# A change to a kernel

A Trainium2 kernel in raw Bass. Each change is traced through the code before it is run; then its result is given, and at the end why.

## The inputs

From the reference program:

~~~python
kernel_name = 'mk_cond_resid_d1_seqx_r2_8d1098'
_drawn_inputs = setup_inputs
def setup_inputs(seed: int=0):
    np.random.seed(seed)
    _w = jnp.asarray
    def _rec_inputs():
        import jax
        import jax.numpy as jnp
        _rk = jax.random.key(seed)
        x = -0.0003929 + 0.9999 * jax.random.normal(jax.random.fold_in(_rk, 1), (64, 128, 2048), jnp.float32)
        _lenS = 128 - jax.random.randint(jax.random.fold_in(_rk, 7), (64,), 0, max(1, 128 // 4) + 1, jnp.int32)
        _lenS2 = 128 - jax.random.randint(jax.random.fold_in(_rk, 8), (64,), 0, max(1, 128 // 4) + 1, jnp.int32)
        itok_B_8_3872 = jax.random.randint(jax.random.fold_in(_rk, 11), (64,), 8, 3873, jnp.int32)
        return (x, itok_B_8_3872)
    x, itok_B_8_3872 = _rec_inputs()
    def _L0_cond_setup():
        import math
        import jax, jax.numpy as jnp
        import numpy as np
        H, N, B, L = (128, 64, 16, 2048)
        DT_MIN, DT_MAX = (0.001, 0.1)
        def _get_kernel(log_dt, C, log_A_real, A_imag, length):
            Cc = C[..., 0] + 1j * C[..., 1]
            dt = jnp.exp(log_dt)
            A = -jnp.exp(log_A_real) + 1j * A_imag
            dtA = A * dt[:, None]
            P = dtA[:, :, None] * jnp.arange(length, dtype=jnp.float32)
            Cs = Cc * (jnp.exp(dtA) - 1.0) / A
            K = 2.0 * jnp.einsum('hn,hnl->hl', Cs, jnp.exp(P)).real
            return K
        key = jax.random.key(seed)
        ks = jax.random.split(key, 6)
        u = jax.random.normal(ks[0], (B, H, L), dtype=jnp.float32)
        length = jax.random.randint(ks[1], (B,), 0, L)
        log_dt = jax.random.uniform(ks[2], (H,), dtype=jnp.float32) * (math.log(DT_MAX) - math.log(DT_MIN)) + math.log(DT_MIN)
        C = jax.random.normal(ks[3], (H, N, 2), dtype=jnp.float32)
        log_A_real = jnp.log(0.5 * jnp.ones((H, N), dtype=jnp.float32))
        A_imag = math.pi * jnp.broadcast_to(jnp.arange(N, dtype=jnp.float32), (H, N))
        D = jax.random.normal(ks[4], (H,), dtype=jnp.float32)
        return {'u': u, 'length': length, 'log_dt': log_dt, 'C': C, 'log_A_real': log_A_real, 'A_imag': A_imag, 'D': D}
    _L0_cond_all = _L0_cond_setup()
    _L0_cond_in = {k: v for k, v in _L0_cond_all.items() if k in ('log_dt', 'C', 'log_A_real', 'A_imag', 'D')}
    del _L0_cond_all
    return {'x': x, 'itok_B_8_3872': itok_B_8_3872, 'L0_cond_log_dt': _L0_cond_in['log_dt'], 'L0_cond_C': _L0_cond_in['C'], 'L0_cond_log_A_real': _L0_cond_in['log_A_real'], 'L0_cond_A_imag': _L0_cond_in['A_imag'], 'L0_cond_D': _L0_cond_in['D']}
def setup_inputs(seed=0):
    import zlib
    import numpy as np
    out = dict(_drawn_inputs(seed))
    spreads = {'L0_cond_log_A_real': (-0.6931471824645996, 0.2)}
    factors = {}
    for name, (base, spread) in spreads.items():
        noise = np.random.default_rng([zlib.crc32(name.encode()), seed]).standard_normal(out[name].shape)
        drawn = base * np.exp(spread * noise) if base else spread * noise
        out[name] = jnp.asarray(drawn.astype(out[name].dtype))
    for name, factor in factors.items():
        out[name] = (out[name] * factor).astype(out[name].dtype)
    return out
~~~

## The kernel

This version passes the check below. Parts that the changes do not touch are left out, as marked.

~~~python
import math
from contextlib import ExitStack
import concourse.bass as bass
from concourse import mybir
ALU = mybir.AluOpType
ACT = mybir.ActivationFunctionType
F32 = mybir.dt.float32
F32R = mybir.dt.float32r
I32 = mybir.dt.int32
B, H, L, N = 64, 128, 2048, 64
P = 128
BLK = 128
CHUNK = 2 * BLK
HALF = L // 2
CPH = HALF // CHUNK
NC = 2 * CPH
SQ = 16
SLOTS = 6
GROUPS = H // SLOTS
KROW = 384
PAD = BLK - 1
POWERS = [2 ** k for k in range(11)]
NPOW = len(POWERS)
# ... lines 24 to 29 stand in the diff
STEPS = [("R", 0), ("R", 1),
         ("B1", 12), ("B2", 12), ("X1", 12), ("X2", 12), ("Y1", 12), ("Y2", 12),
         ("B1", 8), ("B2", 8), ("X1", 8), ("X2", 8), ("Y1", 8), ("Y2", 8),
         ("Y1", 0), ("Y1", 4), ("Y2", 0), ("Y2", 4),
# ... lines 34 to 40 left out
WARM, WARM_K = 16, 6
ROUND = 1.5 * 2.0 ** 23
def s4d_kernel(nc, x, length, log_dt, C, log_A_real, A_imag, D, out):
    ctx = ExitStack()
    with ctx:
        def sb(name, shape, dt=F32):
            return ctx.enter_context(nc.sbuf_tensor(name, shape, dt))
        def sem(name):
            return ctx.enter_context(nc.semaphore(name))
        krows = nc.dram_tensor("krows", [H, KROW], F32)
# ... lines 51 to 53 left out
        dvec = sb("dvec", [P, SQ])
        pw = sb("pw", [P, NPOW])
# ... lines 56 to 59 left out
        wide = sb("wide", [P, 3 * NPOW * N])
        em1 = sb("em1", [P, N])
        small = sb("small", [P, 7, N])
        lre_flat = sb("lre", [P, NPOW * N])
        lim_flat = sb("lim", [P, NPOW * N])
        NXY = sb("NXY", [P, SQ, 2, 3, N])
        mag_flat = sb("mag", [P, NPOW * N])
        NR = sb("NR", [P, 2, 3, 2, N])
        sgn = sb("sgn", [P, 2])
        ksb = sb("ksb", [P, SQ, P])
        ident = sb("ident", [P, P])
        W1 = sb("W1", [P, 2, H, SQ])
        W2 = sb("W2", [P, 2, SQ, H])
        B1 = sb("B1", [P, H, SQ])
        B2 = sb("B2", [P, H, SQ])
        q1 = sb("q1", [P, NPOW * N])
        q2 = sb("q2", [P, NPOW * N])
# ... lines 77 to 83 stand in the diff
        xs = [xall[:, i, :] for i in range(SLOTS)]
        room = sb("room", [P, 8, NC * B])
        uhi = [sb(f"uhi{i}", [P, NC * B], F32R) for i in range(3)]
        ulo = [sb(f"ulo{i}", [P, NC * B], F32R) for i in range(3)]
        uod = [sb("uod0", [P, NC * B]), room[:, 4], sb("uod2", [P, NC * B])]
        turned = [room[:, 2 + i, 0:EVERY].rearrange("p (j b) -> p j b", b=B) for i in range(2)]
        mid = [sb(f"mid{i}", [P, 3, B]) for i in range(2)]
        zhi = [sb(f"zhi{i}", [P, NC * B], F32R) for i in range(2)]
        zlo = [sb(f"zlo{i}", [P, NC * B], F32R) for i in range(2)]
# ... lines 93 to 95 left out
        tw1, tw2 = (room[:, i].rearrange("p (a b c) -> p a b c", a=2, b=SQ) for i in (5, 6))
        pf = [sb("pf0", [P, 2, CHUNK]), room[:, 7].rearrange("p (a q) -> p a q", a=2)]
        fhi = [sb(f"fhi{i}", [P, CHUNK], F32R) for i in range(2)]
        flo = [sb(f"flo{i}", [P, CHUNK], F32R) for i in range(2)]
        traw = [sb(f"traw{i}", [P, CHUNK]) for i in range(2)]
        thi = [sb(f"thi{i}", [P, CHUNK], F32R) for i in range(2)]
        tlo = [sb(f"tlo{i}", [P, CHUNK], F32R) for i in range(2)]
        npn = NPOW * N
# ... lines 104 to 106 left out
        lre = view(lre_flat[:])
        NB = room[:].rearrange("p s t -> p (s t)").rearrange("p (i c n) -> p i c n", i=SQ, n=N)
        mag = view(mag_flat[:])
        sn, sh = (view(ksb[:].rearrange("p g t -> p (g t)"), q * npn) for q in range(2))
        cs = view(wide, npn)
        bsel = NXY[:].rearrange("p i t c n -> p (i t c n)")[:, 0:H * SQ].rearrange("p (h i) -> p h i", i=SQ)
        nb_temps = [xall[:, 4 + q // 2, q % 2 * (HALF // 2):(q % 2 + 1) * (HALF // 2)] for q in range(4)]
        ang, lim = view(wide), view(lim_flat[:])
# ... lines 115 to 117 left out
        xt = [bank("xt_even"), bank("xt_odd")]
        vb = [bank(f"v{i}") for i in range(2)]
        yb = [[bank(f"y{i}{k}") for k in range(2)] for i in range(2)]
        pro = [vb[0], vb[1], yb[0][0], yb[0][1], yb[1][0]]
        k_banks = [vb[1], yb[0][0], yb[1][0], yb[0][0], yb[1][0]]
        b0 = yb[1][1][:, CHUNK:CHUNK + 2 * SQ].rearrange("p (w b) -> p w b", w=2)
        turns = yb[1][1][:, 0:2 * 4 * N].rearrange("p (c k n) -> p c k n", c=2, n=N)
        l1r, norm, g_re, g_im, t1, t2, t3 = (small[:, i, :] for i in range(7))
# ... lines 126 to 137 left out
        s_lam = sem("s_lam")
        s_ex0 = sem("s_ex0")
        s_norm = sem("s_norm")
# ... lines 141 to 159 left out
        s_xini = sem("s_xini")
# ... lines 161 to 171 left out
        s_x = [sem(f"s_x{i}") for i in range(SLOTS)]
        s_out = [sem(f"s_out{i}") for i in range(SLOTS)]
# ... lines 174 to 189 left out
        s_y = sem("s_y")
        s_uhi = sem("s_uhi")
        s_ulo = sem("s_ulo")
        s_uod = sem("s_uod")
        s_zhi = sem("s_zhi")
        s_zlo = sem("s_zlo")
# ... lines 196 to 202 left out
        s_pred = sem("s_pred")
        s_pf = sem("s_pf")
        x_v = x.rearrange("b h (m f t) -> h f b m t", f=2, t=CHUNK)
        o_v = out.rearrange("b h (m f t) -> h f b m t", f=2, t=CHUNK)
# ... lines 207 to 220 left out
        def chan(g, j):
            return g * SLOTS + j
        def chunks(t):
            return t[:, 0:NC * B].rearrange("p (c b) -> p c b", b=B)
        def exists(g, j, d):
            return not isinstance(g, int) or 0 <= chan(g, j) + d < H
        def level(eng, link, table, turn, temps, k):
            m = 2 ** k
            old, new = slice(SQ - m, SQ), slice(SQ - 2 * m, SQ - m)
# ... lines 230 to 237 left out
            eng.tensor_tensor(rc, re, c, ALU.mult)
            eng.tensor_tensor(is_, im, s, ALU.mult)
            eng.tensor_tensor(rs, re, s, ALU.mult)
            link(eng.tensor_tensor(ic, im, c, ALU.mult))
            eng.tensor_tensor(re_new, rc, is_, ALU.subtract)
            return eng.tensor_tensor(im_new, rs, ic, ALU.add)
        def filled(eng, t):
            eng.wait_ge(s_fill[t % BANKS], t // BANKS + 1)
        def four(t):
            name, i = STEPS[t]
            if name == "R":
                return pro[t % BANKS][:, 0:3 * H].rearrange("p (k h) -> p k h", h=H)
            if name in ROWS:
                return pro[t % BANKS][:].rearrange("p (h i) -> p h i", i=4)
            return pro[t % BANKS][:].rearrange("p (i h) -> p i h", h=H)
# ... lines 253 to 257 left out
                return {"B1": B1[:], "B2": B2[:], "X1": W1[:, 0], "Y1": W1[:, 1]}[name][:, :, i:i + 4]
            return W2[:, 1 if name == "Y2" else 0, i:i + 4, :]
        def sign(t):
            return {("R", 1): sgn[:, 1:2]}.get(STEPS[t], sgn[:, 0:1] if STEPS[t][0] in SIGNED else None)
# ... lines 262 to 267 stand in the diff
        block = ctx.enter_context(nc.Block())
        @block.sync
        def _(sp):
            sp.dma_start(prm[:, 0:1], log_dt.rearrange("(h a) -> h a", a=1)).then_inc(s_prm, 16)
            sp.dma_start(prm[:, 1:1 + N], log_A_real).then_inc(s_prm, 16)
            sp.dma_start(cin[:], C.rearrange("h n c -> h (n c)")).then_inc(s_ca, 16)
            sp.dma_start(aim[:], A_imag).then_inc(s_ca, 16)
            for f in range(2):
                sp.dma_start(ilen[f * B:(f + 1) * B, :], length.rearrange("(b a) -> b a", a=1)).then_inc(s_len, 16)
            def load_x(g, j):
# ... lines 278 to 287 stand in the diff
                sp.dma_start(traw[j % 2][:], src).then_inc(s_t[j % 2], 16)
            def store_k(c, g, done):
                dst = bass.AP(krows.ap().tensor, (8 * g[0] + c) * KROW, [[SQ, SQ], [8 * KROW, len(g)], [1, SQ]])
                sp.dma_start(dst, ksb[c * SQ:(c + 1) * SQ, g[0]:g[-1] + 1, c * SQ:(c + 1) * SQ]).then_inc(done, 16)
            for j in range(4):
                load_x(0, j)
            sp.wait_ge(s_pool0, 1)
            sp.dma_start(dvec[SQ - 1:P:SQ, :], D.rearrange("(g c) -> c g", c=8),
                         allow_slow_non_contiguous=True).then_inc(s_d, 16)
            sp.dma_start(krows.ap()[:, CHUNK:CHUNK + PAD], zpad[:]).then_inc(s_kz, 16)
            sp.wait_ge(s_nb, 3)
            for j in range(4, SLOTS):
                load_x(0, j)
            sp.wait_ge(s_kfin, 1)
            for c in range(2):
                store_k(c, range(0, 1), s_kd_first)
            sp.wait_ge(s_kz, 16)
            sp.wait_ge(s_kd_first, 16 * 2)
            for j in range(2):
                load_t(0, j)
            tables_placed(sp)
            sp.dma_start(bsel[0:N], B1[0:N]).then_inc(s_bsel, 16)
            sp.dma_start(bsel[N:P], B2[N:P]).then_inc(s_bsel, 16)
            for c in range(2, 8):
                store_k(c, range(0, 1), s_kd_eight)
            sp.wait_ge(s_kd_eight, 16 * 6)
            def slot(g, j):
                h = chan(g, j)
                start = isinstance(g, int) and g == 0
                early = isinstance(g, int) and g < 2
                if exists(g, j, 3) and not (start and j + 3 < SLOTS):
                    if exists(g, j, -3):
                        sp.wait_ge(s_out[(j + 3) % SLOTS], 32 * on(g, j, 3)[0])
                    load_x(*on(g, j, 3))
                if early and 2 <= h <= 5:
                    sp.wait_ge(s_kfin, 2)
                    for c in range(2 * h - 4, 2 * h - 2):
                        store_k(c, range(1, 5), s_kd_next)
                if early and h == 6:
                    sp.wait_ge(s_kd_next, 16 * 8)
                if early and 6 <= h <= 9:
                    sp.wait_ge(s_kfin, 3)
                    for c in range(2 * h - 12, 2 * h - 10):
                        store_k(c, range(5, SQ), s_kd_rest)
                if early and h == 10:
                    sp.wait_ge(s_kd_rest, 16 * 8)
                if exists(g, j, 2):
                    sp.wait_ge(s_intra, h + 1)
                    load_t(*on(g, j, 2))
                if exists(g, j, -1):
# ... lines 338 to 349 stand in the diff
            def link(ins):
                done[0] += 1
                ins.then_inc(s_gp, 1)
                pool.wait_ge(s_gp, done[0])
# ... lines 354 to 357 left out
            link(pool.iota(mask[0:B, :], pattern=[[2 * CHUNK, CPH], [1, CHUNK]], base=0, channel_multiplier=0))
            link(pool.iota(mask[B:P, :], pattern=[[2 * CHUNK, CPH], [1, CHUNK]], base=CHUNK, channel_multiplier=0))
# ... lines 360 to 364 left out
            for k in range(NPOW):
# ... lines 366 to 369 left out
            pool.wait_ge(s_ex0, 1)
            pool.wait_ge(s_ca, 16 * 2)
            c_re = cin[:].rearrange("p (n c) -> p c n", c=2)[:, 0, :]
# ... lines 373 to 380 stand in the diff
            link(pool.tensor_tensor(t3, c_im, ar, ALU.mult))
            link(pool.tensor_tensor(g_im, c_re, ai, ALU.mult))
            link(pool.tensor_tensor(g_im, g_im, t3, ALU.add))
# ... lines 384 to 386 left out
            pool.tensor_scalar(dvec[:], dvec[:], 1.0, None, ALU.add).then_inc(s_d, 1)
            pool.wait_ge(s_norm, 2)
            pool.tensor_tensor(g_re, g_re, norm, ALU.mult).then_inc(s_g, 1)
            pool.tensor_tensor(g_im, g_im, norm, ALU.mult).then_inc(s_g, 1)
            pool.memset(NB[:, SQ - 1, 1, :], 1.0)
            link(pool.memset(NB[:, SQ - 1, 2, :], 0.0))
            pool.wait_ge(s_lam, 1)
            fine = [(lre[:, k], lim[:, k]) for k in range(4)]
# ... lines 395 to 400 left out
            late = slice(0, SQ // 2)
# ... lines 402 to 404 left out
            pool.tensor_copy(NXY[:, late, 0, 2, :], NXY[:, late, 0, 0, :]).then_inc(s_xdup, 1)
            for n in range(2):
                part = mask[:, n * 512:(n + 1) * 512]
                pool.tensor_scalar(part, part, flen[:, 0:1], None, ALU.is_lt).then_inc(s_mask, 1)
            tables_placed(pool)
            def f_low(g, j):
                pool.wait_ge(s_fhi, chan(g, j) + 1)
                if exists(g, j, -2):
                    pool.wait_ge(s_y, 2 * chan(g, j) - 2)
                pool.tensor_tensor(flo[j % 2][:], pf[j % 2][:, 1, ::-1], fhi[j % 2][:].bitcast(F32),
                                   ALU.subtract).then_inc(s_flo, 1)
            def t_low(g, j):
                pool.wait_ge(s_thi, chan(g, j) + 1)
                pool.tensor_tensor(tlo[j % 2][:], traw[j % 2][:, ::-1], thi[j % 2][:].bitcast(F32),
                                   ALU.subtract).then_inc(s_tlo, 1)
            def channel(g, j):
# ... lines 421 to 429 left out
                if exists(g, j, -2):
                    f_low(*on(g, j, -2))
                    if not exists(g, j, -3):
# ... lines 433 to 438 left out
                if exists(g, j, -2) and exists(g, j, -3):
                    t_low(*on(g, j, -2))
            groups(pool, lambda g, j: channel(g, j) if exists(g, j, -1) else None)
            for h in (H - 2, H - 1):
                f_low(h // SLOTS, h % SLOTS)
                t_low(h // SLOTS, h % SLOTS)
        @block.scalar
        def _(act):
            def copy(dst, src):
                return act.activation(dst, src, ACT.Copy)
            def x_high(g, j):
                act.wait_ge(s_tr, 2 * chan(g, j) + 1)
                copy(uhi[j % 3][:], xt[0][:]).then_inc(s_uhi, 1)
            def x_odd(g, j):
                act.wait_ge(s_tr, 2 * chan(g, j) + 2)
                copy(uod[j % 3][:], xt[1][:]).then_inc(s_uod, 1)
# ... lines 455 to 464 left out
            act.wait_ge(s_angles, 1)
            flat = ang.rearrange("p k n -> p (k n)")
            act.activation(q1[:], flat, ACT.Identity, bias=rnd[:, 0:1],
# ... lines 468 to 475 stand in the diff
            act.activation(sn_flat, flat, ACT.Sin).then_inc(s_sin, 1)
            act.wait_ge(s_sin, 1)
            act.activation(sh_flat, sh_flat, ACT.Square, scale=math.sqrt(2.0)).then_inc(s_sin, 1)
            act.wait_ge(s_sin, 3)
# ... lines 480 to 489 stand in the diff
            def take(first, last):
                for t in range(STEPS.index(first), STEPS.index(last) + 1):
                    if t not in BY_VECTOR:
                        filled(act, t)
                        if sign(t) is None:
                            copy(place(t), four(t)).then_inc(s_free[t % BANKS], 1)
                        else:
                            act.activation(place(t), four(t), ACT.Copy, scale=sign(t)).then_inc(s_free[t % BANKS], 1)
            def double_b(i):
                copy(NB[:, i, 0::3, :], NB[:, i, 1:3, :]).then_inc(s_bdup, 1)
            def double_xy(i, table):
                copy(NXY[:, i, table, 2, :], NXY[:, i, table, 0, :]).then_inc(s_xydup, 1)
            take(("R", 0), ("R", 1))
            both = slice(0, 2)
            act.wait_ge(s_nb, 1)
            double_b(slice(12, 16))
            act.wait_ge(s_nxy, 1)
            double_xy(slice(12, 16), both)
# ... lines 508 to 510 left out
            double_b(slice(8, 12))
            take(("X2", 12), ("Y2", 12))
            act.wait_ge(s_nxy, 2)
            double_xy(slice(8, 12), both)
            take(("B1", 8), ("Y1", 8))
            act.wait_ge(s_nxy, 3)
            double_xy(slice(0, SQ // 2), 1)
# ... lines 518 to 521 left out
            copy(b0[:, 0], B1[:, 0, :])
            copy(b0[:, 1], B2[:, 0, :]).then_inc(s_b0, 1)
# ... lines 524 to 527 left out
            copy(k_all, k_bank).then_inc(s_kz0, 1)
            act.wait_ge(s_kz0, 1)
            at_zero = [t.rearrange("p g (c i) -> p g c i", i=SQ)[:, 0, :, SQ - 1] for t in (k_all, k_bank)]
            act.activation(at_zero[0], at_zero[1], ACT.Identity, bias=dvec[:, 0:1]).then_inc(s_kfin, 1)
            def k_copy(k):
                act.wait_ge(s_kfill, k + 1)
                copy(*k_part(k)).then_inc(s_ksb, 1)
            def e_high(g, j):
                act.wait_ge(s_et, chan(g, j) + 1)
                copy(ehi[j % 2][:], e_bank(j)[:, 0:P]).then_inc(s_ehi, 1)
            def e_odd(g, j):
                copy(eod[j % 2][:], e_bank(j)[:, P:2 * P]).then_inc(s_eod, 1)
            def f_high(g, j):
                if exists(g, j, -1):
                    act.wait_ge(s_pf, chan(g, j))
                else:
                    act.wait_ge(s_pf0, 2)
                if exists(g, j, -2):
                    act.wait_ge(s_y, 2 * chan(g, j) - 2)
                copy(fhi[j % 2][:], pf[j % 2][:, 1, ::-1]).then_inc(s_fhi, 1)
            def t_high(g, j):
                act.wait_ge(s_t[j % 2], 16 * (chan(g, 0) // 2 + j // 2 + 1))
                copy(thi[j % 2][:], traw[j % 2][:, ::-1]).then_inc(s_thi, 1)
            def turned_halves(dst, src):
                copy(dst[0:N], src[N:P])
                return copy(dst[N:P], src[0:N])
            def turn_odds(g, j):
                act.wait_ge(s_in, chan(g, j) + 1)
                turned_halves(turned[j % 2][:, 0:3], chunks(vb[j % 2])[:, 1:6:2]).then_inc(s_turn1, 1)
            def turn_pairs(g, j):
                act.wait_ge(s_pairs, chan(g, j) + 1)
                turned_halves(turned[j % 2][:, 3:5], chunks(vb[j % 2])[:, 2:5:2]).then_inc(s_turn2, 1)
            def turn_evens(g, j):
                act.wait_ge(s_evens, chan(g, j) + 1)
                turned_halves(turned[j % 2][:, 0:3], chunks(vb[j % 2])[:, 2:7:2]).then_inc(s_turn4, 1)
            def z_high(g, j):
                act.wait_ge(s_states, chan(g, j) + 1)
                copy(zhi[j % 2][:, B:], vb[j % 2][:, B:NC * B]).then_inc(s_zhi, 1)
            def slot(g, j):
# ... lines 567 to 578 stand in the diff
                        k_copy(j)
                    t_high(*one)
                if has0:
                    z_high(*here)
                if has2 and has0:
                    x_high(*two)
                    e_high(*two)
                    e_odd(*two)
                if has1:
                    turn_pairs(*one)
# ... lines 589 to 594 stand in the diff
            x_odd(0, 1)
            turn_odds(0, 0)
            e_high(0, 1)
            e_odd(0, 1)
            f_high(0, 0)
            turn_pairs(0, 0)
# ... lines 601 to 606 stand in the diff
            def link(ins):
                done[0] += 1
                ins.then_inc(s_dve, 1)
                dve.wait_ge(s_dve, done[0])
            def less(dst, src, high):
                return dve.tensor_tensor(dst, src, high.bitcast(F32), ALU.subtract)
            def x_low(g, j):
                dve.wait_ge(s_uhi, chan(g, j) + 1)
                return less(ulo[j % 3][:], xt[0][:], uhi[j % 3][:]).then_inc(s_ulo, 1)
# ... lines 616 to 618 left out
            def reduced(step, k, r, src):
                if step == 0:
                    return dve.tensor_scalar(r, src, -87.0, 87.0, ALU.max, ALU.min)
                if step == 1:
                    return dve.tensor_scalar(k, r, LOG2E, ROUND, ALU.mult, ALU.add)
                if step == 2:
                    return dve.tensor_scalar(k, k, ROUND, None, ALU.subtract)
                part = LN2A if step == 3 else LN2B
                return dve.scalar_tensor_tensor(out=r, in0=k, scalar=-part, in1=r, op0=ALU.mult, op1=ALU.add)
            def series(q, k, r, two_k):
                dve.tensor_scalar(two_k.bitcast(I32), k, 127.0, float(2 ** 23), ALU.add, ALU.mult)
                link(dve.tensor_scalar(q, r, 1.0 / math.factorial(7), None, ALU.mult))
                for d in range(6, 0, -1):
                    link(dve.scalar_tensor_tensor(out=q, in0=q, scalar=1.0 / math.factorial(d), in1=r,
                                                  op0=ALU.add, op1=ALU.mult))
            def times_two_k(dst, q, two_k):
                return dve.scalar_tensor_tensor(out=dst, in0=q, scalar=1.0, in1=two_k, op0=ALU.add, op1=ALU.mult)
# ... lines 636 to 647 left out
            k, r, q, src = whole[:, 0:n], q2[:, 0:n], q3[:, 0:n], arg[:, 0:NEXP, :].rearrange("p k n -> p (k n)")
            dve.wait_ge(s_arg, NEXP)
            reduced(0, k, r, src).then_inc(s_round, 1)
            dve.wait_ge(s_pool0, 1)
# ... lines 652 to 657 stand in the diff
            link(reduced(4, k, r, src))
            dve.tensor_scalar(k.bitcast(I32), k, 127.0, float(2 ** 23), ALU.add, ALU.mult)
            link(dve.tensor_scalar(q, r, 1.0 / math.factorial(7), None, ALU.mult))
            for d in (6, 5):
                link(dve.scalar_tensor_tensor(out=q, in0=q, scalar=1.0 / math.factorial(d), in1=r,
                                              op0=ALU.add, op1=ALU.mult))
# ... lines 664 to 666 left out
            for part in (c1, 2 * math.pi - c1):
                link(dve.scalar_tensor_tensor(out=flat, in0=q1[:], scalar=-part, in1=flat, op0=ALU.mult, op1=ALU.add))
            dve.tensor_scalar(flat, flat, 3.1415925, -3.1415925, ALU.min, ALU.max).then_inc(s_ang, 1)
            for d in range(4, 0, -1):
                link(dve.scalar_tensor_tensor(out=q, in0=q, scalar=1.0 / math.factorial(d), in1=r,
                                              op0=ALU.add, op1=ALU.mult))
            link(times_two_k(mag[:, 0:NPOW:STRIDE, :], q.rearrange("p (k n) -> p k n", n=N),
                             k.rearrange("p (k n) -> p k n", n=N)))
            dve.tensor_tensor(em1[:], q[:, 0:N], k[:, 0:N], ALU.mult)
            for d in range(1, STRIDE):
                new = mag[:, d:NPOW:STRIDE, :]
# ... lines 678 to 703 stand in the diff
                return NXY[:, i, :, c, :]
            def y_table(i, c):
                return NXY[:, i, 1, c, :]
# ... lines 707 to 715 stand in the diff
            dve.wait_ge(s_nxy, 2)
            level(dve, link, y_table, coarse[3], temps, 3).then_inc(s_nxy, 1)
            dve.wait_ge(s_nxy, 3)
            level(dve, link, x_table, coarse[3], temps, 3).then_inc(s_nxy, 1)
            for k in range(2):
                dve.memset(zhi[k][:, 0:B].bitcast(F32), 0.0)
                dve.memset(zlo[k][:, 0:B].bitcast(F32), 0.0)
# ... lines 723 to 728 left out
            def add_d(g):
                k0 = ksb[:, g, :].rearrange("p g (c i) -> p g c i", i=SQ)[:, :, :, SQ - 1]
                d0 = dvec[:, g].unsqueeze(2).broadcast_to([P, g.stop - g.start, 8])
                dve.wait_ge(s_d, 17)
                dve.tensor_tensor(k0, k0, d0, ALU.add).then_inc(s_kfin, 1)
            square = [P, SQ, SQ]
            def first_table(n):
                w1, w2 = (w.unsqueeze(2).broadcast_to(square) for w in (W1[:, n, 0, :], W2[:, n, :, 0]))
                b1, b2 = (b0[:, w].unsqueeze(1).broadcast_to(square) for w in range(2))
                prod1, prod2 = (t[:, n * CHUNK:(n + 1) * CHUNK] for t in (yb[0][0], q2))
                dve.tensor_tensor(prod1.rearrange("p (b c) -> p b c", b=SQ), w1, b1, ALU.mult)
                link(dve.tensor_tensor(prod2.rearrange("p (b c) -> p b c", b=SQ), w2, b2, ALU.mult))
                dve.tensor_tensor(pf[0][:, n], prod1, prod2, ALU.subtract).then_inc(s_pf0, 1)
            def e_low(g, j):
                dve.wait_ge(s_eod, chan(g, j) + 1)
                less(elo[j % 2][:], e_bank(j)[:, 0:P], ehi[j % 2][:]).then_inc(s_elo, 1)
            def choose(g, j, part):
# ... lines 746 to 751 stand in the diff
            def pairs(g, j):
                h, z, m, w = chan(g, j), chunks(vb[j % 2]), mid[j % 2], turned[j % 2]
                dve.wait_ge(s_turn1, h + 1)
                times(m[:], w[:, 0:3], h, 1, z[:, 2:7:2]).then_inc(s_mid1, 1)
                dve.wait_ge(s_mid1, h + 1)
                times(z[:, 2:7:2], z[:, 1:6:2], h, 0, m[:]).then_inc(s_pairs, 1)
            def fours(g, j):
                h, z, m, w = chan(g, j), chunks(vb[j % 2]), mid[j % 2], turned[j % 2]
# ... lines 760 to 767 left out
            def odds(g, j):
                h, z, m, w = chan(g, j), chunks(vb[j % 2]), mid[j % 2], turned[j % 2]
                dve.wait_ge(s_turn4, h + 1)
                times(m[:], w[:, 0:3], h, 1, z[:, 3:8:2]).then_inc(s_mid4, 1)
                dve.wait_ge(s_mid4, h + 1)
                times(z[:, 3:8:2], z[:, 2:7:2], h, 0, m[:]).then_inc(s_states, 1)
            def z_low(g, j):
                dve.wait_ge(s_zhi, chan(g, j) + 1)
                less(zlo[j % 2][:, B:], vb[j % 2][:, B:NC * B], zhi[j % 2][:, B:]).then_inc(s_zlo, 1)
            def slot(g, j):
# ... lines 778 to 789 stand in the diff
                if has0:
                    z_low(*here)
                if has2 and has0:
                    x_low(*two)
                    e_low(*two)
                if has1:
                    fours(*one)
                if isinstance(g, int) and g == 0 and j == 1:
                    dve.wait_ge(s_ksb, 1)
                    add_d(slice(1, 5))
                if isinstance(g, int) and g == 0 and j == 4:
                    dve.wait_ge(s_ksb, 4)
                    add_d(slice(5, SQ))
# ... lines 803 to 808 stand in the diff
            pairs(0, 0)
            e_low(0, 1)
# ... lines 811 to 819 stand in the diff
            def keep_warm(n, bank):
                for _ in range(n):
                    pe.transpose(bank[:, 0:P], ident[:], ident[:])
            def turn_x(g, j, par):
                pe.wait_ge(s_x[j], 32 * (g + 1))
                if exists(g, j, -1):
                    pe.wait_ge(s_uod if par else s_ulo, chan(g, j))
                for c in range(CPH):
                    b = 2 * c + par
                    mm = pe.transpose(xt[par][:, c * P:(c + 1) * P], xs[j][:, b * BLK:(b + 1) * BLK], ident[:])
                mm.then_inc(s_tr, 1)
            def turn_e(g, j):
                if exists(g, j, -1):
                    pe.wait_ge(s_pf, chan(g, j))
                else:
                    pe.wait_ge(s_pf0, 1)
                if exists(g, j, -3):
                    pe.wait_ge(s_pred, 2 * chan(g, j) - 4)
                pe.transpose(e_bank(j)[:, 0:P], pf[j % 2][:, 0, 0:P], ident[:])
                pe.transpose(e_bank(j)[:, P:2 * P], pf[j % 2][:, 0, P:2 * P], ident[:]).then_inc(s_et, 1)
            def three(o, a_hi, a_lo, b_hi, b_lo, start, stop):
                pe.matmul(o, a_hi, b_hi, start=start, stop=False, skip_group_check=True)
                pe.matmul(o, a_hi, b_lo, start=False, stop=False, skip_group_check=True)
                return pe.matmul(o, a_lo, b_hi, start=False, stop=stop, skip_group_check=True)
            def chunk_sums(g, j):
                h, k = chan(g, j), j % 2
                cols = slice(0, EVERY)
                v = vb[k][:, B:NC * B]
                pe.wait_ge(s_uhi, h + 1)
                pe.wait_ge(s_elo, h + 1)
                pe.wait_ge(s_ulo, h + 1)
                if exists(g, j, -2):
                    pe.wait_ge(s_zlo, h - 1)
                three(v, ehi[k][:], elo[k][:], uhi[j % 3][:, cols], ulo[j % 3][:, cols], True, False)
                pe.wait_ge(s_eod, h + 1)
                pe.wait_ge(s_uod, h + 1)
                pe.matmul(v, eod[k][:], uod[j % 3][:, cols], start=False, stop=True,
                          skip_group_check=True).then_inc(s_in, 1)
            def y_cols(g, j, c):
                return yb[j % 2][c // 2][:, (c % 2) * CHUNK:(c % 2 + 1) * CHUNK]
            def toep_even(g, j, c):
                k, b = j % 2, slice(c * P, (c + 1) * P)
                if c == 0:
                    pe.wait_ge(s_tlo, chan(g, j) + 1)
                    if not exists(g, j, -1):
                        pe.wait_ge(s_pf0, 2)
                    if exists(g, j, -2):
                        pe.wait_ge(s_pred, 2 * chan(g, j) - 2)
                three(y_cols(g, j, c), uhi[j % 3][:, b], ulo[j % 3][:, b], thi[k][:], tlo[k][:], c % 2 == 0, False)
            def toep_odd(g, j, c):
                k, b = j % 2, slice(c * P, (c + 1) * P)
                mm = pe.matmul(y_cols(g, j, c)[:, BLK:2 * BLK], uod[j % 3][:, b], traw[k][:, :BLK - 1:-1], start=False,
                               stop=False, skip_group_check=True)
                if c == CPH - 1:
                    mm.then_inc(s_intra, 1)
            def from_state(g, j, c):
                k, b = j % 2, slice(c * P, (c + 1) * P)
                if c == 0:
# ... lines 878 to 884 stand in the diff
                has0, has1, has2 = exists(g, j, 0), exists(g, j, 1), exists(g, j, 2)
                first = isinstance(g, int) and g == 0 and j == 0
                if has1 and not first:
                    chunk_sums(*one)
                if has2 and not first:
                    turn_x(*two, 0)
                    turn_x(*two, 1)
                if isinstance(g, int) and g == 0 and 1 <= j <= 4:
                    pe.wait_ge(s_pred, 2 * j - 1)
# ... lines 894 to 896 left out
                if has0:
                    for c in range(2):
                        toep_even(*here, c)
                        toep_odd(*here, c)
                if has2 and has0:
                    turn_e(*two)
                if has0:
                    for c in range(2, CPH):
                        toep_even(*here, c)
                        toep_odd(*here, c)
                    for c in range(CPH):
                        from_state(*here, c)
            def source(t, r):
# ... lines 910 to 916 left out
                return NXY[:, i + r, 0 if name[0] == "X" else 1, a:a + 2]
            def turn(first, last):
                for t in range(STEPS.index(first), STEPS.index(last) + 1):
                    if t >= BANKS:
                        pe.wait_ge(s_free[t % BANKS], t // BANKS)
                    for r in range(3 if STEPS[t][0] == "R" else 4):
# ... lines 923 to 925 left out
                        mm = pe.transpose(dst, source(t, r).rearrange("p c n -> p (c n)"), ident[:])
                    mm.then_inc(s_fill[t % BANKS], 1)
# ... lines 928 to 931 left out
            def k_fenced(k):
                re, im = slice(0, N), slice(N, P)
                for n, g in enumerate(K_GROUPS[k]):
                    mm = pe.matmul(k_banks[k][:, n * P:(n + 1) * P], yk(re, g), bk(B1, re, g), start=n == 0, stop=False,
                                   skip_group_check=True)
                mm.then_inc(s_khalf, 1)
                pe.wait_ge(s_khalf, k + 1)
                for n, g in enumerate(K_GROUPS[k]):
                    mm = pe.matmul(k_banks[k][:, n * P:(n + 1) * P], yk(im, g), bk(B2, im, g), start=False, stop=True,
                                   skip_group_check=True)
                mm.then_inc(s_kfill, 1)
            def k_rest(k):
                pe.wait_ge(s_bsel, 32)
                every = slice(0, P)
# ... lines 946 to 953 stand in the diff
            pe.wait_ge(s_bdup, 1)
            turn(("B1", 12), ("B2", 12))
            pe.wait_ge(s_xydup, 1)
# ... lines 957 to 967 left out
            pe.wait_ge(s_blate, 2)
            turn(("B2", 0), ("B2", 4))
            pe.wait_ge(s_nxy, 4)
# ... lines 971 to 982 stand in the diff
            turn_x(0, 2, 0)
            turn_x(0, 2, 1)
            chunk_sums(0, 1)
# ... lines 986 to 1002 left out
~~~

## The check

Each version is built for the chip and then run in the instruction-level simulator with its race detector on. The run must end, and the outputs must be finite and agree with the reference within bounds. A version can fail by a data race, a semaphore race, a deadlock, NaN or inf, wrong values, a read of memory that it has not written, or a refusal by the build. The simulator fills memory that was never written with NaN and refuses most reads of bytes that still belong to an earlier tile. The race detector takes semaphore waits and drains, with what follows from them, as order. Queue order serves between TensorE's matmuls and transposes, except in the row-tile case below; on another engine it does not order a compute instruction's write after an earlier compute instruction's read, whatever the distance. It also counts as data races, when nothing orders them, two engines on one PSUM bank and 32-partition quadrant, reads included; two matmuls from different row tiles of one tiling mode into one bank and quadrant; and two Pool instructions in which different Q7 cores both read or both write the same 16 partitions, the cores being counted from each operand's start partition. A wait on an engine's compute instruction covers its earlier compute instructions. Most reads of SBUF or PSUM bytes last written under another tensor's name are refused, padding included.

## Change 1, to the kernel above

~~~diff
--- before.py
+++ after.py
@@ -24,6 +24,7 @@
 R_POW = POWERS.index(CHUNK)
 A_POW = POWERS.index(SQ)
 EVERY = (NC - 1) * B
+LAST = [slice(0, 512), slice(512, 768), slice(768, HALF)]
 STRIDE = 4
 NEXP = len(POWERS[::STRIDE])
 BANKS = 5
@@ -77,7 +78,7 @@
         q3 = sb("q3", [P, NPOW * N])
         q4 = sb("q4", [P, NPOW * N])
         RV = sb("RV", [P, 8, H])
-        tick = sb("tick", [P, 2])
+        tick = sb("tick", [P, 5])
         zpad = sb("zpad", [P, PAD])
         mask = sb("mask", [P, HALF], I32)
         xall = sb("xall", [P, SLOTS, HALF])
@@ -262,6 +263,11 @@
         def tables_placed(eng):
             for t in range(T_K - BANKS, T_K):
                 eng.wait_ge(s_free[t % BANKS], t // BANKS + 1)
+        def store_last(eng, cols, f):
+            j = (H - 1) % SLOTS
+            m = slice(cols.start // CHUNK, cols.stop // CHUNK)
+            eng.dma_start(o_v[H - 1, f, :, m],
+                          xs[j][f * B:(f + 1) * B, :].rearrange("p (m t) -> p m t", t=CHUNK)[:, m]).then_inc(s_out[j], 16)
         def k_part(k):
             g = K_GROUPS[k]
             return ksb[:, g[0]:g[-1] + 1, :], k_banks[k][:, 0:len(g) * P].rearrange("p (g t) -> p g t", t=P)
@@ -278,10 +284,10 @@
                 for f in range(2):
                     sp.dma_start(xs[j][f * B:(f + 1) * B, :].rearrange("p (m t) -> p m t", t=CHUNK),
                                  x_v[chan(g, j), f]).then_inc(s_x[j], 16)
-            def store(g, j, m=slice(0, CPH)):
+            def store(g, j):
                 for f in range(2):
-                    sp.dma_start(o_v[chan(g, j), f, :, m],
-                                 xs[j][f * B:(f + 1) * B, :].rearrange("p (m t) -> p m t", t=CHUNK)[:, m]
+                    sp.dma_start(o_v[chan(g, j), f],
+                                 xs[j][f * B:(f + 1) * B, :].rearrange("p (m t) -> p m t", t=CHUNK)
                                  ).then_inc(s_out[j], 16)
             def load_t(g, j):
                 src = bass.AP(krows.ap().tensor, chan(g, j) * KROW, [[1, P], [1, CHUNK]])
@@ -338,12 +344,12 @@
                     sp.wait_ge(s_pred, 2 * h)
                     store(*on(g, j, -1))
             groups(sp, slot)
-            last = ((H - 1) // SLOTS, (H - 1) % SLOTS)
-            for part in range(2):
-                sp.wait_ge(s_pred, 2 * H - 1 + part)
-                store(*last, slice(part * CPH // 2, (part + 1) * CPH // 2))
+            for n, cols in enumerate(LAST):
+                sp.wait_ge(s_pred, 2 * H - 1 + n)
+                store_last(sp, cols, 0)
             for j in range(SLOTS):
-                sp.wait_ge(s_out[j], 32 * len(range(j, H, SLOTS)) + (32 if j == last[1] else 0))
+                more = 32 * (len(LAST) - 1) if j == (H - 1) % SLOTS else 0
+                sp.wait_ge(s_out[j], 32 * len(range(j, H, SLOTS)) + more)
         @block.gpsimd
         def _(pool):
             done = [0]
@@ -373,8 +379,7 @@
             c_im = cin[:].rearrange("p (n c) -> p c n", c=2)[:, 1, :]
             pool.tensor_tensor(t1, ar, ar, ALU.mult)
             link(pool.tensor_tensor(t2, ai, ai, ALU.mult))
-            link(pool.tensor_tensor(norm, t1, t2, ALU.add))
-            pool.tensor_scalar(norm, norm, 0.5, None, ALU.mult).then_inc(s_norm, 1)
+            pool.tensor_tensor(norm, t1, t2, ALU.add).then_inc(s_norm, 1)
             link(pool.tensor_tensor(t3, c_im, ai, ALU.mult))
             link(pool.tensor_tensor(g_re, c_re, ar, ALU.mult))
             link(pool.tensor_tensor(g_re, t3, g_re, ALU.subtract))
@@ -468,8 +473,6 @@
                            scale=1.0 / (2 * math.pi)).then_inc(s_whole, 1)
             act.wait_ge(s_whole, 1)
             act.activation(q1[:], q1[:], ACT.Identity, bias=rnd[:, 1:2]).then_inc(s_whole, 1)
-            x_high(0, 0)
-            x_odd(0, 0)
             act.wait_ge(s_ang, 1)
             sn_flat, sh_flat = (t.rearrange("p k n -> p (k n)") for t in (sn, sh))
             act.activation(sh_flat, flat, ACT.Sin, scale=0.5).then_inc(s_sin, 1)
@@ -480,10 +483,12 @@
             act.activation(cs.rearrange("p k n -> p (k n)"), sh_flat, ACT.Identity, bias=pw[:, 0:1],
                            scale=-1.0).then_inc(s_sin, 1)
             act.wait_ge(s_lam, 1)
+            copy(NXY[:, SQ - 1, 0, 0, :], lre[:, 0, :])
+            copy(NXY[:, SQ - 1, 0, 1, :], lim[:, 0, :]).then_inc(s_xini, 1)
+            act.wait_ge(s_lam, 2)
             copy(turns[:, 0], lre[:, A_POW:A_POW + 4, :])
             copy(turns[:, 1], lim[:, A_POW:A_POW + 4, :]).then_inc(s_turns, 1)
-            copy(NXY[:, SQ - 1, 0, 0, :], lre[:, 0, :])
-            copy(NXY[:, SQ - 1, 0, 1, :], lim[:, 0, :]).then_inc(s_xini, 1)
+            act.wait_ge(s_lam, 3)
             for c, part in enumerate((lre, lim)):
                 copy(NR[:, c], part[:, R_POW:, :].unsqueeze(2).broadcast_to([P, 3, 2, N])).then_inc(s_rot, 1)
             act.wait_ge(s_pool0, 1)
@@ -567,12 +572,11 @@
                 here, one, two = (g, j), on(g, j, 1), on(g, j, 2)
                 has0, has1, has2 = exists(g, j, 0), exists(g, j, 1), exists(g, j, 2)
                 first = isinstance(g, int) and g == 0 and j == 0
-                if first:
-                    turn_odds(*one)
                 if has0:
                     turn_evens(*here)
                 if has1 and not first:
                     f_high(*one)
+                if has1:
                     turn_odds(*one)
                 if has1:
                     if isinstance(g, int) and g == 0 and 1 <= j <= 4:
@@ -589,6 +593,8 @@
                 if has2 and has0:
                     x_odd(*two)
             tables_placed(act)
+            x_high(0, 0)
+            x_odd(0, 0)
             e_high(0, 0)
             e_odd(0, 0)
             x_high(0, 1)
@@ -601,6 +607,9 @@
             t_high(0, 0)
             f_high(0, 1)
             groups(act, slot)
+            for n, cols in enumerate(LAST):
+                act.wait_ge(s_pred, 2 * H - 1 + n)
+                store_last(act, cols, 1)
         @block.vector
         def _(dve):
             done = [0]
@@ -652,6 +661,8 @@
             dve.tensor_tensor(ang[:, 1:, :], ang[:, 0, :].unsqueeze(1).broadcast_to([P, NPOW - 1, N]),
                               pw[:, 1:].unsqueeze(2).broadcast_to([P, NPOW - 1, N]), ALU.mult).then_inc(s_angles, 1)
             flat = ang.rearrange("p k n -> p (k n)")
+            dve.wait_ge(s_norm, 1)
+            dve.reciprocal(norm, norm).then_inc(s_norm, 1)
             dve.wait_ge(s_rounded, 2)
             dve.wait_ge(s_round, 1)
             link(reduced(3, k, r, src))
@@ -678,26 +689,26 @@
                 old = mag[:, d - 1:NPOW - 1:STRIDE, :]
                 link(dve.tensor_tensor(new, old, old, ALU.mult))
             dve.scalar_tensor_tensor(out=em1[:], in0=k[:, 0:N], scalar=-1.0, in1=em1[:], op0=ALU.add, op1=ALU.add)
-            dve.wait_ge(s_norm, 1)
-            dve.reciprocal(norm, norm).then_inc(s_norm, 1)
-            x_low(0, 0)
             dve.wait_ge(s_sin, 3)
             link(dve.scalar_tensor_tensor(out=t1, in0=sh[:, 0, :], scalar=-1.0, in1=mag[:, 0, :], op0=ALU.mult, op1=ALU.mult))
-            dve.tensor_tensor(lim, mag, sn, ALU.mult)
+            dve.tensor_tensor(lim[:, 0:A_POW], mag[:, 0:A_POW], sn[:, 0:A_POW], ALU.mult)
             dve.tensor_tensor(l1r, em1[:], t1, ALU.add)
             dve.wait_ge(s_sin, 4)
-            dve.tensor_tensor(lre, mag, cs, ALU.mult).then_inc(s_lam, 1)
+            def powers(lo, hi, parts):
+                for to, by in parts:
+                    ins = dve.tensor_tensor(to[:, lo:hi], mag[:, lo:hi], by[:, lo:hi], ALU.mult)
+                ins.then_inc(s_lam, 1)
+            powers(0, A_POW, [(lre, cs)])
+            powers(A_POW, R_POW, [(lim, sn), (lre, cs)])
             dve.wait_ge(s_lam, 1)
             l1i = lim[:, 0, :]
             dve.wait_ge(s_g, 2)
-            dve.tensor_tensor(t1, l1i, g_im, ALU.mult)
-            dve.tensor_tensor(t3, l1i, g_re, ALU.mult)
-            dve.tensor_tensor(t2, l1r, g_re, ALU.mult)
-            link(dve.tensor_tensor(em1[:], l1r, g_im, ALU.mult))
+            for to, part, g in ((t1, l1i, g_im), (t3, l1i, g_re), (t2, l1r, g_re), (em1[:], l1r, g_im)):
+                ins = dve.scalar_tensor_tensor(out=to, in0=part, scalar=2.0, in1=g, op0=ALU.mult, op1=ALU.mult)
+            link(ins)
             dve.tensor_tensor(NXY[:, SQ - 1, 1, 0, :], t2, t1, ALU.add)
             dve.tensor_tensor(NXY[:, SQ - 1, 1, 1, :], t3, em1[:], ALU.subtract).then_inc(s_yini, 1)
             dve.wait_ge(s_turns, 1)
-            dve.wait_ge(s_uod, 1)
             temps = [xt[0], q2, xt[1], q4]
             coarse = [(turns[:, 0, k], turns[:, 1, k]) for k in range(4)]
             def both(i, c):
@@ -707,9 +718,9 @@
             def x_table(i, c):
                 return NXY[:, i, 0, c, :]
             dve.wait_ge(s_xini, 1)
-            dve.wait_ge(s_ulo, 1)
             dve.wait_ge(s_yini, 1)
             link(level(dve, link, both, coarse[0], temps, 0))
+            powers(R_POW, NPOW, [(lim, sn), (lre, cs)])
             level(dve, link, both, coarse[1], temps, 1).then_inc(s_nxy, 1)
             dve.wait_ge(s_nxy, 1)
             level(dve, link, both, coarse[2], temps, 2).then_inc(s_nxy, 1)
@@ -746,6 +757,12 @@
                 a = part * 512
                 dve.memset(tick[:, part:part + 1], 0.0)
                 dve.copy_predicated(xs[j][:, a:a + 512], mask[:, a:a + 512], yb[j % 2][part][:]).then_inc(s_pred, 1)
+            def choose_last(n, cols):
+                j = (H - 1) % SLOTS
+                a = cols.start - cols.start % 512
+                dve.memset(tick[:, 2 + n:3 + n], 0.0)
+                dve.copy_predicated(xs[j][:, cols], mask[:, cols],
+                                    yb[j % 2][cols.start // 512][:, cols.start - a:cols.stop - a]).then_inc(s_pred, 1)
             def times(out, src, h, k, other):
                 return dve.scalar_tensor_tensor(out=out, in0=src, scalar=RV[:, k:k + 1, h], in1=other,
                                                 op0=ALU.mult, op1=ALU.add)
@@ -778,12 +795,14 @@
                 h = chan(g, j)
                 here, one, two, back = (g, j), on(g, j, 1), on(g, j, 2), on(g, j, -1)
                 has0, has1, has2, hasb = exists(g, j, 0), exists(g, j, 1), exists(g, j, 2), exists(g, j, -1)
+                if not has1:
+                    odds(*here)
                 if hasb:
                     dve.wait_ge(s_y, 2 * h - 1)
                     choose(*back, 0)
                     dve.wait_ge(s_y, 2 * h)
                     choose(*back, 1)
-                if has0:
+                if has0 and has1:
                     odds(*here)
                 if has1:
                     pairs(*one)
@@ -803,6 +822,7 @@
             dve.wait_ge(s_b0, 1)
             tables_placed(dve)
             first_table(0)
+            x_low(0, 0)
             e_low(0, 0)
             first_table(1)
             x_low(0, 1)
@@ -811,9 +831,9 @@
             fours(0, 0)
             dve.wait_ge(s_mask, 2)
             groups(dve, slot)
-            for part in range(2):
-                dve.wait_ge(s_y, 2 * H - 1 + part)
-                choose((H - 1) // SLOTS, (H - 1) % SLOTS, part)
+            for n, cols in enumerate(LAST):
+                dve.wait_ge(s_y, 2 * H - 1 + n)
+                choose_last(n, cols)
         @block.tensor
         def _(pe):
             pe.wait_ge(s_pool0, 1)
@@ -878,7 +898,7 @@
                     pe.wait_ge(s_flo, chan(g, j) + 1)
                     pe.wait_ge(s_zlo, chan(g, j) + 1)
                 mm = three(y_cols(g, j, c), zhi[k][:, b], zlo[k][:, b], fhi[k][:], flo[k][:], False, c % 2 == 1)
-                if c % 2:
+                if c % 2 or c == 2 and not exists(g, j, 1):
                     mm.then_inc(s_y, 1)
             def slot(g, j):
                 here, one, two = (g, j), on(g, j, 1), on(g, j, 2)
@@ -946,8 +966,6 @@
                 for n, g in enumerate(K_GROUPS[k]):
                     mm = pe.matmul(k_banks[k][:, n * P:(n + 1) * P], yk(every, g), bk(bsel, every, g), start=True, stop=True)
                 mm.then_inc(s_kfill, 1)
-            turn_x(0, 0, 0)
-            turn_x(0, 0, 1)
             pe.wait_ge(s_rot, 2)
             turn(("R", 0), ("R", 1))
             keep_warm(WARM, pro[BANKS - 1])
@@ -971,12 +989,13 @@
             turn(("X1", 0), ("X1", 4))
             pe.wait_ge(s_xdup, 1)
             turn(("X2", 0), ("X2", 4))
-            keep_warm(WARM_K, xt[1])
             for t in range(STEPS.index(("Y1", 0)), STEPS.index(("B2", 4)) + 1):
                 pe.wait_ge(s_free[t % BANKS], t // BANKS + 1)
             k_fenced(0)
+            turn_x(0, 0, 0)
+            turn_x(0, 0, 1)
+            turn_e(0, 0)
             turn_x(0, 1, 0)
-            turn_e(0, 0)
             turn_x(0, 1, 1)
             chunk_sums(0, 0)
             turn_e(0, 1)
~~~

### Trace

1. Hunks in order.
- `LAST` is new: column ranges 0:512, 512:768, 768:1024. `tick` grows from 2 to 5 columns.
- `store_last` is new (o_v, xs[1], s_out[1]). `store` loses its `m`. SP stores f=0 in three parts, and its final count changes.
- Pool drops the 0.5 on `norm`.
- ACT moves x_high/x_odd(0,0) behind its tables, splits its s_lam waits into 1, 2, 3, reorders turn_odds in the first slot, and stores f=1 at the end.
- DVE moves the reciprocal earlier, splits lre/lim into `powers`, multiplies by 2.0, moves x_low(0,0), adds `choose_last`, and runs odds first in the last slot.
- PE adds an s_y increment for c == 2 on the last channel, moves turn_x(0,0,*) and drops the keep_warm on xt[1].

2. Are the normalisation values kept? Before, norm = 0.5|A|² and its reciprocal was 2/|A|². Now the reciprocal is 1/|A|², and all four products carry `scalar=2.0`, so both NXY entries come out the same. s_norm: Pool gives 1, DVE waits 1 and gives 2, Pool waits 2. Pool's `norm` comes before its own wait for 2, and needs s_ex0 and s_ca. The line that raises s_ex0 is left out. DVE later writes t1, which Pool read for `norm`; the s_norm wait of 1 comes before that write.

3. The split powers. A_POW = index(16) = 4, R_POW = index(256) = 8, NPOW = 11. lim[0:4] is written after s_sin 3; lre[0:4] after s_sin 4 gives s_lam 1. Pool's `fine` uses k 0..3, which is covered. ACT copies lre[:,0] and lim[:,0] (s_xini), then waits 2, and `turns` takes 4..7, which is covered. NR takes 8..10 after s_lam 3. Is there a cycle? DVE raises 2 before waiting on s_turns, and raises 3 after level 0, which needs s_turns, s_xini and s_yini. ACT gives the first two before waiting for 3, and DVE itself gives s_yini. No cycle. The late `powers` reads sn in ksb, cs in `wide`, and mag. ACT's first printed ksb write, `copy(k_all, k_bank)`, follows its s_lam 3 wait in program order, so the wait protects sn. Any hidden reuse of `wide` cannot be judged.

4. xt banks. DVE uses xt[0] and xt[1] as temps until the x_table level, the fourth s_nxy increment. PE's `pe.wait_ge(s_nxy, 4)` comes before the moved turn_x(0,0,0), so the new transposes come after the temps. The dropped waits on s_uod and s_ulo protected reads that no longer happen early.

5. The new opening, walked. PE: k_fenced(0), turn_x(0,0,0) s_tr=1, turn_x(0,0,1) s_tr=2, turn_e(0,0) waiting s_pf0 1, turn_x(0,1,0) waiting s_ulo 1. DVE: first_table(0) gives s_pf0 1, x_low(0,0) waits s_uhi 1 and gives s_ulo 1, e_low(0,0) waits s_eod 1. ACT: x_high waits s_tr 1, x_odd 2, e_high s_et 1. Each wait points at something already reachable. ACT's read of xt[0] comes before DVE's through s_uhi, and PE's rewrite follows s_ulo.

6. First ACT slot: turn_evens(0,0) now comes before turn_odds(0,1). They use turned[0] and turned[1]. DVE's odds(0,0) comes before pairs(0,1), so the order agrees.

7. Last slot, h=127, g=21, j=1. `if not has1: odds(*here)` waits s_turn4 128, given by turn_evens(127), which waits s_evens 128 from fours(127) in slot 126. choose(126) waits s_y 253 and 254, produced in PE's slot 126. Moving odds up creates no cycle. The mid[1] rewrite follows fours through s_evens and s_turn4.

8. Store counts. Slot 1 holds 22 channels (1, 7, ..., 127). Earlier ones give 21*32 = 672, the last gives 6*16 = 96, in all 768. The wait is 32*22 + 64 = 768. ACT's stores wait for s_pred 255 and up, later than any intermediate s_out[1] wait of SP for loading channel 127. The slices m 0:2, 2:3, 3:4 are in range. tick columns 2, 3, 4 fit in 5.

9. Last channel's s_y. `if c % 2 or c == 2 and not exists(g, j, 1)`: CPH = 4, and chan + 1 = 128 does not exist. Before this channel s_y = 254. c=1 gives 255, c=2 gives 256, c=3 gives 257. choose_last waits 255, 256, 257, so the numbers agree and nothing hangs.

10. Which banks do those waits release? `yb[j % 2][c // 2]` puts c=0,1 in yb[1][0] and c=2,3 both in yb[1][1], at columns 0:256 and 256:512. Each such bank is 512 fp32, one 2 KiB bank. For n=0 DVE reads yb[1][0] after c=1, while PE is on yb[1][1]: separate banks. For n=1, cols = 512:768, a = 512, and `copy_predicated` reads yb[1][1][:, 0:256] after s_y >= 256. PE incremented at c=2 and goes straight on to from_state(c=3), three matmuls into yb[1][1][:, 256:512] over all 128 partitions.

11. Does any wait hold c=3 behind that read, or the read behind c=3? In from_state the waits seen stand under `if c == 0`, and the loop `for c in range(CPH)` has none between c=2 and c=3. DVE waits only for 256; its next wait, 257, comes after choose_last(1). Disjoint columns do not help: the Trainium skill's PSUM page makes TensorE writing and VectorE reading one bank and quadrant at once a collision even at disjoint columns. The older code waited for c=3 before reading that bank.

12. Weighing: arithmetic, counts and progress appear sound. The certain fault is the unordered pair on bank yb[1][1], all four quadrants: PE's c=3 matmuls against DVE's second last-channel select. It comes at the end of the run, and nothing earlier was found to fail. The forecast is a data race reported as a PSUM bank conflict.

Verdict before the run: it fails with a data race (chance of passing: 4 in 100).

### Result

The version failed with a data race.

~~~text
PsumBankConflict: PSUM bank conflict (core 0): DVE READ(y11) and the earlier PE WRITE(y11) both use PSUM bank 7, partitions 0-31, and nothing orders them: the earlier instruction is PE instruction #5511 and engine DVE is only synchronized with PE instructions through #5508.
Prior Instruction I-4769 :  PE Matmult out=[dt.float32@y11_set+256:[[512, 128], [1, 256]]] in=[dt.float32r@fhi1_set:[[256, 128], [1, 256]], dt.float32r@zlo1_set+384:[[512, 128], [1, 128]]] start_tensor_calc=False stop_tensor_calc=True tile_size=(128, 128) tile_position=(0, 0)  update:S[s_y]++1
Current Instruction I-3000 : DVE CopyPredicated out=[dt.float32@xall_set+1536:[[6144, 128], [1, 256]]] in=[dt.int32@mask_set+512:[[1024, 128], [1, 256]], dt.float32@y11_set:[[512, 128], [1, 256]]]  update:S[s_pred]++1
~~~

## Trying a fix

Step 11 found this fault: PE #5511 is the third c=3 matmul, writing y11+256 from zlo1+384, while DVE I-3000 is the n=1 select into xall+1536. #5508, three earlier, is c=2's last matmul, whose added s_y increment released that read.

~~~diff
--- before.py
+++ after.py
@@ -833,5 +833,5 @@
             groups(dve, slot)
             for n, cols in enumerate(LAST):
-                dve.wait_ge(s_y, 2 * H - 1 + n)
+                dve.wait_ge(s_y, 2 * H - 1 + min(n, 1))
                 choose_last(n, cols)
         @block.tensor
@@ -899,5 +899,5 @@
                     pe.wait_ge(s_zlo, chan(g, j) + 1)
                 mm = three(y_cols(g, j, c), zhi[k][:, b], zlo[k][:, b], fhi[k][:], flo[k][:], False, c % 2 == 1)
-                if c % 2 or c == 2 and not exists(g, j, 1):
+                if c % 2:
                     mm.then_inc(s_y, 1)
             def slot(g, j):
~~~

For the last channel, s_y reaches 255 after c=1 and 256 after c=3, so both selects from y11 follow every write to that bank. The waits become 255, 256, 256 and cannot exceed the final count. The three s_pred increments and six stores stay, so s_out[1] still ends at 768. The fault came near the end of the run; the remaining risk is in the last selects and stores, whose columns are disjoint. Chance of passing: 93 in 100.

The patched version passed the check.

The pass confirms that the last channel's waits and counts close with s_y ending at 256; the patched version was not run on a chip. It cures the fault by ordering both selects of yb[1][1] after c = 3. It gives up the overlap of the 512:768 select with c = 3's matmuls. The three-part selects and stores stay. No hunk was tested alone.

## Why change 1 failed

The deciding rule is in the Trainium skill's PSUM page: TensorE writing and VectorE reading one bank and quadrant need order, even at disjoint columns. Before the change, s_y reached 2 * H only after c = 3, and DVE waited for that count before reading this bank.

A chip is exposed too: by that page an overlap raises `PSUM_COLLISION` and can corrupt the read. How often the two would overlap was not run.

The trace in hindsight. Steps 10 and 11 decided it.

One statement is false. Step 3 calls `copy(k_all, k_bank)` "ACT's first printed ksb write". sn and sh are views of ksb, so the printed Sin activations write it earlier. Those come before the reads, so the conclusion of step 3 stands.

The recounts hold: 22 channels in slot 1, 672 + 96 = 768 on s_out[1], and s_y 254 before the last channel.

Step 2 (who raises s_ex0) and step 3 (reuse of `wide`) rested on left-out lines. The patched version keeps those parts and passed, which settles these doubts for the simulator.

To carry over. When a completion signal is split so that a reader may start on part of a PSUM bank, check whether the writer's next piece goes to the same 2 KiB bank and quadrants, since disjoint columns do not separate two engines there.
